# A change to a kernel

A Trainium2 kernel in raw Bass. Each change is traced through the code before it is run; then its result is given, and at the end why.

## The inputs

The reference program's inputs, by name, type and shape:

~~~text
x: float32 [16, 128, 256]
ctx_1024: float32 [16, 128, 256]
L0_attn_Wq: float32 [256, 1024]
L0_attn_Wk: float32 [256, 1024]
L0_attn_Wv: float32 [256, 1024]
L0_attn_Wg: float32 [256, 1024]
L0_attn_Wo: float32 [1024, 256]
L0_xattn_W: float32 [256, 256]
L0_ffn_gate_w: float32 [8, 256]
L0_ffn_down_w: float32 [8, 64, 256]
L0_ffn_down_b: float32 [8, 64]
L0_ffn_up_w: float32 [8, 256, 64]
L0_ffn_up_b: float32 [8, 256]
~~~

## The kernel

This version passes the check below. Parts that the changes do not touch are left out, as marked.

~~~python
from contextlib import ExitStack
import numpy as np
import concourse.bass as bass
from concourse import mybir
P = 128
F32 = mybir.dt.float32
F32R = mybir.dt.float32r
U32 = mybir.dt.uint32
ALU = mybir.AluOpType
ACT = mybir.ActivationFunctionType
AX = mybir.AxisListType.X
LN_EPS = 1e-5
NORM_EPS = 1e-12
TOPW_EPS = 1e-8
LEVELS = 7
BLOCK = 32
OUTER = LEVELS - 1
INNER = 5
KEEPS = INNER
CARRIES = OUTER - 1
def shape_constants(sequences):
    ident = np.eye(P, dtype=np.float32)
    s = np.arange(P)[:, None] % BLOCK
    t = np.arange(BLOCK)[None, :]
# ... lines 25 to 31 stand in the diff
    B, T, D = x.shape
    H = wq.shape[1] // P
    KC = D // P
    GB = 4
    NG = B // GB
    N = GB * T
    U = NG * H
    E = gateT.shape[1]
    BN = expert.shape[0] // E
    TOP_K = 2
    assert T == P and D == 256 and N == 512 and E == 8 and TOP_K * BN == P and H == 8
    with ExitStack() as stack:
        def sb(name, shape, dt=F32):
            return stack.enter_context(nc.sbuf_tensor(name, shape, dt))
        def bank(name):
            return stack.enter_context(nc.psum_tensor(name, [P, 512], F32))
        def sem(name):
            return stack.enter_context(nc.semaphore(name))
# ... lines 50 to 52 left out
        wo_sb = sb("wo_sb", [P, H, D])
        xw_sb = sb("xw_sb", [P, KC, D])
        gate_sb = sb("gate_sb", [P, KC, E])
        upb_sb = sb("upb_sb", [P, D])
        ident = sb("ident", [P, P])
        N_IN = GB * BLOCK
        owned = sb("owned", [P, INNER, N_IN])
        lanes = sb("lanes", [P, 2])
# ... lines 61 to 64 left out
        x_buf = sb("x_buf", [P, 2, GB, D])
        ctx_sb = sb("ctx_sb", [P, GB, D])
# ... lines 67 to 71 left out
        xn = sb("xn", [P, GB, D])
# ... lines 73 to 81 left out
        blocks = sb("blocks", [P, GB, BLOCK])
# ... lines 83 to 85 left out
        x_mid = sb("x_mid", [P, GB, D])
# ... lines 87 to 90 left out
        hidden = probs
# ... lines 92 to 96 left out
        gated = sb("gated", [P, KC, GB, E])
        logits = sb("logits", [P, GB, E])
        gate_max = sb("gate_max", [P, GB])
        gate_exp = sb("gate_exp", [P, GB, E])
        gate_sum = sb("gate_sum", [P, GB])
        top_val = sb("top_val", [P, GB, 8])
        top_idx = sb("top_idx", [P, GB, 8], U32)
        row_idx = sb("row_idx", [P, GB], U32)
        top_sum = sb("top_sum", [P, GB])
        top_w = sb("top_w", [P, GB, TOP_K])
        weight_k = sb("weight_k", [P, GB, TOP_K])
        weight_e = sb("weight_e", [P, GB])
        weight_col = sb("weight_col", [P, GB])
        sel = sb("sel", [P, GB, 2 * D + 1])
# ... lines 111 to 118 left out
        AT_NEAR, AT_FAR, AT_NORM = 0, 2 * BLOCK, 6 * BLOCK
        HALF = BLOCK // 2
# ... lines 121 to 128 left out
        g_mm, q_mm, k_mm, v_mm, norm_mm, level_mm, o_mm, oT_mm, wo_mm, tail_mm = (
            sem(n) for n in ("g_mm", "q_mm", "k_mm", "v_mm", "norm_mm", "level_mm", "o_mm", "oT_mm", "wo_mm",
                             "tail_mm"))
# ... lines 132 to 144 left out
        small, idx_set, weight_e_set, up_set, out_set = (
            sem(n) for n in ("small", "idx_set", "weight_e_set", "up_set", "out_set"))
        pool_mm = sem("pool_mm")
        half_mm, half_out, half_row, half_rstd = (
            (sem(n + "0"), sem(n + "1")) for n in ("half_mm", "half_out", "half_row", "half_rstd"))
        def tail_slot(n, place):
# ... lines 151 to 159 left out
            if place == "S" and h == 0 and 2 <= i < NG:
# ... lines 161 to 165 left out
            if place == "B" and h == 3 and i + 1 < NG:
# ... lines 167 to 171 left out
            if place == "B" and h == 7 and 0 <= t < NG - 2:
                found = [("downT", t, 0), ("downT", t, 1)]
            if place == "B" and h == 0 and 2 <= i < NG:
                found = [("up", i - 2, 0), ("up", i - 2, 1)]
            return found
        def fill_order():
# ... lines 178 to 191 left out
            t = NG - 1
            order.extend([("oT", U - 2), ("o", U - 1), ("downT", t - 1, 0), ("downT", t - 1, 1), ("oT", U - 1),
                          ("hid", t - 1, 0), ("up", t - 1, 0), ("up", t - 1, 1), ("gate", t, 0), ("gate", t, 1),
# ... lines 195 to 202 left out
        def freed_by(name):
            kind, n = name[0], name[1]
# ... lines 205 to 231 left out
        hidden_third = states[:, KC].rearrange("p (b t) -> p b t", b=GB)
        def up_home(b):
            if b == GB - 1:
                return ring_of(("gate", NG - 1, 1))[:, 0:D]
            return half_bank[b // 2][0][:, D * (b % 2):D * (b % 2) + D]
# ... lines 237 to 267 left out
        def _(sp):
# ... lines 269 to 276 left out
            def store(t, z):
                sp.wait_ge(out_set, 2 * t + z + 1)
                b = GB * t + 2 * z
                rows = x_mid if t < NG - 1 else last_rows
                sp.dma_start(out[b:b + 2].rearrange("b t d -> t b d"), rows[:, 2 * z:2 * z + 2]).then_inc(out_free, 16)
# ... lines 282 to 287 left out
            for dst, src in ((owned, owned_c), (lanes, lanes_c)):
                sp.dma_start(dst[:], src).then_inc(c_in, 16)
            sp.dma_start(wo_sb[:], wo.rearrange("(h p) n -> p h n", p=P)).then_inc(w_in, 16)
            load_x(1)
            for dst, src in ((xw_sb, xwT), (gate_sb, gateT)):
                sp.dma_start(dst[:], src.rearrange("(c p) n -> p c n", p=P)).then_inc(w_in, 16)
            sp.dma_start(upb_sb[:], up_b).then_inc(w_in, 16)
            load_ctxT(0)
            load_ctx(0)
            for i in range(1, NG):
                sp.wait_ge(tail_mm, TAIL["keys", i - 1, 1])
# ... lines 299 to 305 left out
                sp.wait_ge(tail_mm, TAIL["cross", i - 1, 1])
# ... lines 307 to 310 left out
            for m in range(2):
                sp.wait_ge(out_set, 2 * NG + m)
                sp.dma_start(out[B - 2 + m], last_rows[:, 2 + m]).then_inc(out_free, 16)
            sp.wait_ge(out_free, 16 * (2 * NG + 1))
        @block.gpsimd
        def _(pool):
# ... lines 317 to 335 left out
            def fetch_experts(t, sequences, k=0):
                pool.wait_ge(idx_set, t + 1 + k)
                if t < NG - 1:
                    positive(pool, out_set, 2 * t)
                for b in sequences:
                    nc.gpsimd.indirect_dma_start(
                        rows_of(t)[:, b], None, expert,
                        bass.IndirectOffsetOnAxis(ap=row_idx[:, b:b + 1], axis=0)).then_inc(sel_in[b // 2], 16)
# ... lines 344 to 365 left out
            for z, step in ((0, 1), (1, 1), (0, 2), (1, 2)):
                pool.wait_ge(half_row[z], AT_VAR if step == 1 else AT_VAR2)
# ... lines 368 to 372 left out
        def _(act):
# ... lines 374 to 432 left out
            def tail_to(dst, name, s):
                act.wait_ge(tail_mm, TAIL[name])
                nc.scalar.copy(dst, ring_of(name)[:]).then_inc(s, 1)
# ... lines 436 to 438 left out
            def probs_out(t):
                act.wait_ge(max_set, t + 1)
                src = ring_of(("scores", t, 0))
                for b in range(GB):
                    last = nc.scalar.activation(probs[:, b], src[:, T * b:T * b + T], ACT.Exp,
                                                bias=neg_max[:, b:b + 1], accum_out=prob_sum[:, b:b + 1])
                last.then_inc(probs_set, 1)
            def gate_exp_out(t, of=slice(0, GB), k=0):
                act.wait_ge(logits_set, t + 1 + k)
                nc.scalar.activation(gate_exp[:, of], logits[:, of], ACT.Exp).then_inc(gate_exp_set, 1)
            def downT_out(t, z):
                tail_to(downT[:, 2 * z:2 * z + 2].rearrange("p b c n -> p (b c n)"), ("downT", t, z), downT_set)
            def gelu(t):
                act.wait_ge(tail_mm, TAIL["hid", t, 0])
                src = ring_of(("hid", t, 0))
                for b in range(GB):
                    last = nc.scalar.activation((hidden_third if t == NG - 2 else hidden)[:, b], src[:, T * b:T * b + T], ACT.Gelu,
                                                bias=sel[:, b, 2 * D:2 * D + 1])
# ... lines 457 to 536 left out
            def half_probs(z):
                act.wait_ge(half_row[z], AT_NEG_MAX)
                for m in range(2):
                    b = 2 * z + m
                    last = nc.scalar.activation(probs[:, b], half_bank[z][0][:, T * m:T * m + T], ACT.Exp,
                                                bias=neg_max[:, b:b + 1], accum_out=prob_sum[:, b:b + 1])
# ... lines 543 to 547 left out
            def half_gelu(z):
                act.wait_ge(half_mm[z], MM_HID)
                for m in range(2):
                    b = 2 * z + m
                    nc.scalar.activation(hidden[:, b], half_bank[z][1][:, T * m:T * m + T], ACT.Gelu,
                                         bias=last_sel[:, b, 2 * D:2 * D + 1]).then_inc(half_out[z], 1)
# ... lines 554 to 565 left out
            nc.scalar.activation(gate_exp[:], logits[:], ACT.Exp, scale=1.0 / T).then_inc(gate_exp_set, 1)
# ... lines 567 to 572 left out
        def _(dve):
# ... lines 574 to 576 left out
            def ln_variance(name, src):
# ... lines 578 to 587 left out
                nc.vector.tensor_scalar(var_eps[:], mean_var[:, :, 1], LN_EPS, None, ALU.add).then_inc(ln_var, 1)
            def ln_normalize(name, src, read):
                dve.wait_ge(ln_rstd, NORM_AT[name] + 1)
                if read is not None:
                    dve.wait_ge(tail_mm, TAIL[read])
# ... lines 593 to 596 left out
            def decay(n, l):
# ... lines 598 to 602 left out
                if l < OUTER:
# ... lines 604 to 606 left out
                    nc.vector.tensor_tensor(halves(l, w, True), halves(l - 1, w, True), by, ALU.mult).then_inc(decayed, 1)
                else:
                    for operand, at, span in ((0, T - BLOCK, 2), (1, 0, 1)):
                        src, dst = (view(states, tile_q(m) + operand * N + at, [[T, GB], [1, BLOCK]])
# ... lines 611 to 622 left out
            def span_products(n):
                m = N // 2
                odd = view(alpha, 1, [[2, m]])
                nc.vector.tensor_tensor(odd, view(alpha, 0, [[2, m]]), odd, ALU.mult).then_inc(span_set, 1)
                for l in range(2, INNER + 1):
# ... lines 628 to 630 left out
                    nc.vector.tensor_tensor(spans[:, span_at(l):span_at(l) + m], view(src, at, [[2 * step, m]]),
                                            view(src, at + step, [[2 * step, m]]), ALU.mult).then_inc(span_set, 1)
            def q_decayed(n):
                dve.wait_ge(q_set, n + 1)
                dve.wait_ge(span_set, INNER * n + 1)
                nc.vector.tensor_tensor(view(states, tile_q(1), NATURAL), view(states, raw_q(n), ODD_LAST),
                                        view(alpha, 0, NATURAL), ALU.mult).then_inc(decayed, 1)
            def keep(n, k):
# ... lines 639 to 650 left out
                to = 2 ** k if k > 0 else 0
# ... lines 652 to 664 left out
            def v_scaled(n):
# ... lines 666 to 670 left out
                nc.vector.tensor_tensor(v_sb[:, pair % 2, 2 * half:2 * half + 2],
                                        ring_of(("v", n))[:].rearrange("p (b h v) -> p b h v", b=2, h=2), by,
                                        ALU.mult).then_inc(v_set, 1)
            def o_scaled(n):
# ... lines 675 to 677 left out
                nc.vector.tensor_tensor(o_sb[:], ring_of(("o", n))[:].rearrange("p (b v) -> p b v", b=GB),
                                        rnorm[:, (n - 1) % 4, 0:GB].unsqueeze(2).broadcast_to([P, GB, P]),
                                        ALU.mult).then_inc(o_set, 1)
            def residual(t):
                positive(dve, out_free, 16 * 2 * t)
                dve.wait_ge(x_in[t % 2], 16 * (t // 2 + 1))
                for z in range(2):
                    dve.wait_ge(wo_mm, 2 * t + z + 1)
                    nc.vector.tensor_tensor(x_mid[:, 2 * z:2 * z + 2], accs[z][:].rearrange("p (b d) -> p b d", b=2),
                                            x_buf[:, t % 2, 2 * z:2 * z + 2], ALU.add).then_inc(mid_set, 1)
                dve.wait_ge(mid_set, 2 * t + 2)
            def scores_max(t):
                dve.wait_ge(tail_mm, TAIL["scores", t, 0])
# ... lines 691 to 693 left out
                nc.vector.tensor_scalar(neg_max[:], row_max[:], -1.0, None, ALU.mult).then_inc(max_set, 1)
            def probs_rsum(t):
                dve.wait_ge(probs_set, t + 1)
                nc.vector.reciprocal(prob_rsum[:], prob_sum[:]).then_inc(rsum_set, 1)
            def cross_residual(t):
                dve.wait_ge(rsum_set, t + 1)
                for z in range(2):
                    dve.wait_ge(tail_mm, TAIL["cross", t, z])
                    src = ring_of(("cross", t, z))
                    for m in range(2):
                        b = 2 * z + m
                        ins = nc.vector.scalar_tensor_tensor(
                            out=x_mid[:, b], in0=src[:, D * m:D * m + D], scalar=prob_rsum[:, b:b + 1],
                            in1=x_mid[:, b], op0=ALU.mult, op1=ALU.add)
                    ins.then_inc(cross_set, 1)
# ... lines 709 to 713 left out
            def pool_rows(t):
                dve.wait_ge(x3T_set, KC * (t + 1))
                nc.vector.tensor_reduce(pooled[:], rowsT[:].rearrange("p c (b t) -> p c b t", b=GB), AX,
                                        ALU.add).then_inc(pooled_set, 1)
            def gate_products(t, of=slice(0, GB)):
                count = of.stop - of.start
                positive(dve, logits_in, t)
                nc.vector.tensor_tensor(gated[:, :, of], pooled[:, :, of].unsqueeze(3).broadcast_to([P, KC, count, E]),
                                        gate_sb[:].unsqueeze(2).broadcast_to([P, KC, count, E]),
                                        ALU.mult).then_inc(gated_set, 1)
            def gate_logits(t, of=slice(0, GB), k=0):
                count = of.stop - of.start
                dve.wait_ge(tail_mm, TAIL["gate", t, k])
                nc.vector.tensor_scalar(logits[:, of].rearrange("p b e -> p (b e)"),
                                        ring_of(("gate", t, k))[:, 0:count * E], 1.0 / T, None,
                                        ALU.mult).then_inc(logits_in, 1)
# ... lines 730 to 736 left out
            def link(ins, plain=False):
                ins.then_inc(small, 1)
                steps[0] += 1
                (wait_first if plain else dve.wait_ge)(small, steps[0])
            def choose(t, of=slice(0, GB), k=0):
# ... lines 742 to 747 left out
                for b in range(of.start, of.stop):
                    ins = nc.vector.max(top_val[:, b], gate_exp[:, b])
                link(ins, True)
                for b in range(of.start, of.stop):
                    ins = nc.vector.max_index(top_idx[:, b], top_val[:, b], gate_exp[:, b])
# ... lines 753 to 755 left out
                for j in range(TOP_K):
                    of_k = slice(BN * j, BN * j + BN)
                    ins = nc.vector.tensor_scalar(row_idx[of_k, of], top_idx[of_k, of, j], float(BN), lanes[of_k, 0:1],
                                                  ALU.mult, ALU.add)
                ins.then_inc(idx_set, 1)
            def choice_weights(t, of=slice(0, GB)):
                count = of.stop - of.start
                link(nc.vector.tensor_tensor(top_sum[:, of], top_val[:, of, 0], top_val[:, of, 1], ALU.add))
                link(nc.vector.tensor_scalar(top_sum[:, of], top_sum[:, of], TOPW_EPS, None, ALU.add))
                link(nc.vector.reciprocal(top_sum[:, of], top_sum[:, of]))
                nc.vector.tensor_scalar(weight_k[:, of], top_idx[:, of, 0:TOP_K], lanes[:, 1:2], None, ALU.is_equal)
                link(nc.vector.tensor_tensor(top_w[:, of], top_val[:, of, 0:TOP_K],
                                             top_sum[:, of].unsqueeze(2).broadcast_to([P, count, TOP_K]), ALU.mult))
                for j in range(TOP_K):
                    of_k = slice(BN * j, BN * j + BN)
                    nc.vector.tensor_copy(weight_col[of_k, of], top_w[of_k, of, j])
                link(nc.vector.tensor_tensor(weight_k[:, of], weight_k[:, of], top_w[:, of], ALU.mult))
                nc.vector.tensor_tensor(weight_e[:, of], weight_k[:, of, 0], weight_k[:, of, 1],
                                        ALU.add).then_inc(weight_e_set, 1)
            def weigh_up(t, of=slice(0, GB)):
# ... lines 776 to 778 left out
                dve.wait_ge(weight_e_set, t + 1)
                up = rows_of(t)[:, of, D:2 * D]
                nc.vector.tensor_tensor(up, up, weight_col[:, of].unsqueeze(2).broadcast_to([P, of.stop - of.start, D]),
                                        ALU.mult).then_inc(up_set, 1)
            def last_residual(t, of=(0, 1)):
                for z in of:
                    dve.wait_ge(tail_mm, TAIL["up", t, z])
                    two = slice(2 * z, 2 * z + 2)
                    nc.vector.tensor_tensor(x_mid[:, two], ring_of(("up", t, z))[:].rearrange("p (b d) -> p b d", b=2),
                                            x_mid[:, two], ALU.add).then_inc(out_set, 1)
            def tail_part(n, place):
# ... lines 790 to 794 left out
                if at == (0, "end") and i >= 2:
                    last_residual(i - 2)
# ... lines 797 to 811 left out
                if i + 1 < NG:
# ... lines 813 to 819 left out
                if t >= 0:
                    if at == (4, "late"):
                        ln_normalize(("cross", t), x_mid, ("xT", i + 1, 1) if i + 1 < NG else ("x2T", t, 1))
# ... lines 823 to 830 left out
                    if at == (6, "end"):
                        choice_weights(t)
# ... lines 833 to 883 left out
            weigh_up(NG - 2)
            o_scaled(U - 1)
            def done(ins, z):
                ins.then_inc(half_row[z], 1)
            def half_sum(z, step):
                dve.wait_ge(half_mm[z], MM_WO if step == AT_MID else MM_AV)
                two = slice(2 * z, 2 * z + 2)
                if step == AT_MID:
                    done(nc.vector.tensor_tensor(last_rows[:, two], half_bank[z][0][:].rearrange("p (b d) -> p b d", b=2),
                                                 last_rows[:, two], ALU.add), z)
                else:
                    dve.wait_ge(half_row[z], AT_RSUM)
                    for m in range(2):
                        b = 2 * z + m
                        ins = nc.vector.scalar_tensor_tensor(
                            out=last_rows[:, b], in0=half_bank[z][0][:, D * m:D * m + D], scalar=prob_rsum[:, b:b + 1],
                            in1=last_rows[:, b], op0=ALU.mult, op1=ALU.add)
                    done(ins, z)
            def half_variance(z, step):
                two = slice(2 * z, 2 * z + 2)
                dve.wait_ge(half_row[z], step)
                for b in (2 * z, 2 * z + 1):
                    ins = nc.vector.bn_stats(stats[:, b], last_rows[:, b])
                done(ins, z)
                dve.wait_ge(half_row[z], step + 1)
                for b in (2 * z, 2 * z + 1):
                    ins = nc.vector.bn_aggr(mean_var[:, b], stats[:, b])
                done(ins, z)
                dve.wait_ge(half_row[z], step + 2)
                done(nc.vector.tensor_scalar(var_eps[:, two], mean_var[:, two, 1], LN_EPS, None, ALU.add), z)
            def half_xn(z, count):
                dve.wait_ge(half_rstd[z], count)
                for b in (2 * z, 2 * z + 1):
                    ins = nc.vector.tensor_scalar(xn[:, b], last_rows[:, b], mean_var[:, b, 0:1], rstd[:, b:b + 1],
                                                  ALU.subtract, ALU.mult)
                done(ins, z)
            def half_max(z):
                two = slice(2 * z, 2 * z + 2)
# ... lines 922 to 924 left out
                dve.wait_ge(half_row[z], AT_MAX)
                done(nc.vector.tensor_scalar(neg_max[:, two], row_max[:, two], -1.0, None, ALU.mult), z)
            def half_rsum(z):
                two = slice(2 * z, 2 * z + 2)
                dve.wait_ge(half_out[z], TO_PROBS)
                done(nc.vector.reciprocal(prob_rsum[:, two], prob_sum[:, two]), z)
            def half_gated(z):
                of = pair[z]
                dve.wait_ge(pool_mm, z + 1)
                nc.vector.tensor_tensor(gated[:, :, of],
                                        view(ring_of(("gate", t, z)), 0, [[2, KC], [1, 2], [0, E]]),
                                        gate_sb[:].unsqueeze(2).broadcast_to([P, KC, 2, E]),
                                        ALU.mult).then_inc(gated_set, 1)
            def half_choose(z):
                dve.wait_ge(tail_mm, TAIL["gate", t, z])
                sums = ring_of(("gate", t, z))
                for m in range(2):
                    ins = nc.vector.max(top_val[:, 2 * z + m], sums[:, E * (m + 1):E * (m + 2)])
                link(ins, True)
                for m in range(2):
                    ins = nc.vector.max_index(top_idx[:, 2 * z + m], top_val[:, 2 * z + m],
                                              sums[:, E * (m + 1):E * (m + 2)])
                link(ins)
                dve.wait_ge(sel_in[z], 16 * 2 * t)
                for j in range(TOP_K):
                    of_k = slice(BN * j, BN * j + BN)
                    ins = nc.vector.tensor_scalar(row_idx[of_k, pair[z]], top_idx[of_k, pair[z], j], float(BN),
                                                  lanes[of_k, 0:1], ALU.mult, ALU.add)
                ins.then_inc(idx_set, 1)
            def choice_probs():
                nc.vector.tensor_tensor(logits[:], top_val[:], top_val[:, :, 0:1].broadcast_to([P, GB, E]),
                                        ALU.subtract).then_inc(logits_set, 1)
                last_residual(t - 1, (1,))
                dve.wait_ge(gate_exp_set, t + 1)
                link(nc.vector.tensor_reduce(gate_sum[:], gate_exp[:], AX, ALU.add))
                link(nc.vector.reciprocal(gate_sum[:], gate_sum[:]))
                link(nc.vector.tensor_tensor(top_val[:], gate_exp[:],
                                             gate_sum[:].unsqueeze(2).broadcast_to([P, GB, E]), ALU.mult))
            def half_last():
                dve.wait_ge(half_mm[0], MM_UP + 1)
                two = slice(0, 2)
                nc.vector.tensor_tensor(last_rows[:, two], half_bank[0][0][:].rearrange("p (b d) -> p b d", b=2),
                                        last_rows[:, two], ALU.add).then_inc(out_set, 1)
                for m in range(2):
                    dve.wait_ge(half_mm[1], MM_UP + m)
                    nc.vector.tensor_tensor(last_rows[:, 2 + m], up_home(2 + m), last_rows[:, 2 + m],
                                            ALU.add).then_inc(out_set, 1)
            t = NG - 1
            pair = (slice(0, 2), slice(2, 4))
            half_sum(0, AT_MID)
            half_variance(0, AT_MID)
            half_sum(1, AT_MID)
            half_xn(0, 1)
            half_variance(1, AT_MID)
            half_xn(1, 1)
            half_max(0)
            half_max(1)
            half_rsum(0)
            half_sum(0, AT_SUM2)
            half_variance(0, AT_SUM2)
            half_rsum(1)
            half_sum(1, AT_SUM2)
            half_xn(0, 2)
            half_variance(1, AT_SUM2)
            half_gated(0)
            last_residual(t - 1, (0,))
            half_xn(1, 2)
            half_choose(0)
            half_gated(1)
            half_choose(1)
            choice_probs()
            choice_weights(t)
            weigh_up(t, pair[0])
            weigh_up(t, pair[1])
            half_last()
        @block.tensor
        def _(pe):
            mm = nc.tensor.matmul
            PARTS = ((HI, HI), (HI, LO), (LO, HI))
            filled = [0]
            def fill(name):
                j = filled[0]
                assert ORDER[j] == name
                filled[0] += 1
                if j >= 4:
                    s, value = freed_by(ORDER[j - 4])
                    pe.wait_ge(s, value)
                return ring[j % 4]
            def project(w, name):
                n = name[1]
                i, h = divmod(n, H)
                dst = fill(name)
                if h == 0:
                    pe.wait_ge(xT_lo, KC * (i + 1))
                for c in range(KC):
                    for k, (a, b) in enumerate(PARTS):
                        last = mm(dst[:], w[:, a, c, P * h:P * h + P], xnT[:, i % 2, b, c],
                                  start=(c == 0 and k == 0), stop=(c == KC - 1 and k == 2))
                return last
            def project_v(n):
                i, h = divmod(n, H)
                pair, half = h // 2, h % 2
                dst = fill(("v", n))
                for k in range(2):
                    b = 2 * half + k
                    for c in range(KC):
                        for part, (a, w) in enumerate(PARTS):
                            last = mm(dst[:, 2 * P * k:2 * P * k + 2 * P], xnT[:, i % 2, a, c, T * b:T * b + T],
# ... lines 1033 to 1035 left out
            def block_products(left, right, queries, at, row, columns):
                for b in range(GB):
                    for r in range(T // BLOCK):
                        start = T * b + BLOCK * r
                        to = at + b * row
                        last = mm(lo_bank[BLOCK * r:BLOCK * r + BLOCK, to:to + columns], view(states, left + start, [[1, BLOCK]]),
                                  view(states, right + start, queries), start=True, stop=True)
                return last
            def levels(n, run):
# ... lines 1045 to 1051 left out
                for l in run:
# ... lines 1053 to 1058 left out
                    elif l == 1:
                        last = block_products(tile_k(1), raw_q(n) + 2, [[tile_q(1) - raw_q(n), 2], [4, 8], [1, 2]],
                                              HALF, ROW, BLOCK)
                    elif l < INNER:
                        last = block_products(tile_k(l), tile_q(l) + w, [[2 * w, BLOCK // (2 * w)], [1, w]],
                                              level_at(l), HALF, HALF)
                    elif l == INNER:
                        for b in range(GB):
                            m, col = b % 2, AT_NEAR + w * (b // 2)
                            for s in (0, 2 * BLOCK):
                                row = s + BLOCK * m
                                last = mm(hi_bank[row:row + BLOCK, col:col + w],
                                          view(states, tile_k(l) + T * b + s, [[1, BLOCK]]),
                                          view(states, tile_q(l) + T * b + s + w, [[1, w]]), start=True, stop=True)
                    else:
                        for b in range(GB):
                            m, col = b % 2, AT_FAR + w * (b // 2)
                            for s, of in ((0, l), (BLOCK, l - 1)):
                                row = s + 2 * BLOCK * m
                                last = mm(hi_bank[row:row + BLOCK, col:col + w],
                                          view(states, tile_k(of) + T * b + s, [[1, BLOCK]]),
                                          view(states, tile_q(l - 1) + T * b + w,
                                               [[tile_q(l) - tile_q(l - 1) + BLOCK, 2], [1, BLOCK]]),
                                          start=True, stop=True)
                    last.then_inc(level_mm, 1)
            def norms(m):
# ... lines 1085 to 1089 left out
                for a in range(2):
                    if (a == 0 and m < -1) or (a == 1 and m + 2 >= U):
                        continue
                    for b in range(GB):
                        for r in range(T // BLOCK):
                            at, to = T * b + BLOCK * r, AT_NORM + GB * a + b
                            last = mm(hi_bank[BLOCK * r:BLOCK * r + BLOCK, to:to + 1], squares[:, a, at:at + BLOCK],
                                      ones[:], start=True, stop=True)
                last.then_inc(norm_mm, 1)
            def attend(n):
                dst = fill(("o", n))
# ... lines 1101 to 1104 left out
                for b in range(GB):
                    last = mm(dst[:, P * b:P * b + P], attnT[:, b], v_sb[:, n // 2 % 2, b, n % 2], start=True, stop=True)
                last.then_inc(o_mm, 1)
            def attend_transposed(n):
                dst = fill(("oT", n))
                pe.wait_ge(o_set, n + 1)
                for b in range(GB):
                    last = nc.tensor.transpose(dst[:, P * b:P * b + P], o_sb[:, b], ident[:])
                last.then_inc(oT_mm, 1)
            def output_projection(n):
# ... lines 1115 to 1120 left out
                for b in range(GB):
                    z, m = b // 2, b % 2
                    last = mm(accs[z][:, D * m:D * m + D], oT_sb[:, n % 2, T * b:T * b + T], wo_sb[:, h],
                              start=(h == 0 and m == 0), stop=(h == H - 1 and m == 1))
                    if h == H - 1 and m == 1:
                        last.then_inc(wo_mm if i < NG - 1 else half_mm[z], 1)
            def transposed(name):
                dst = fill(name)
                c = name[2]
                for b in range(GB):
                    last = nc.tensor.transpose(dst[:, T * b:T * b + T], xn[:, b, P * c:P * c + P], ident[:])
                return last
            def scores(t):
                dst = fill(("scores", t, 0))
                pe.wait_ge(x2T_set, KC * (t + 1))
                pe.wait_ge(keys_set, KC * (t + 1))
                for b in range(GB):
                    for c in range(KC):
                        last = mm(dst[:, T * b:T * b + T], rowsT[:, c, T * b:T * b + T], projT[:, c, b],
                                  start=(c == 0), stop=(c == KC - 1))
                return last
            def probs_transposed(t):
                dst = fill(("probsT", t, 0))
                pe.wait_ge(probs_set, t + 1)
                for b in range(GB):
                    last = nc.tensor.transpose(dst[:, T * b:T * b + T], probs[:, b], ident[:])
                return last
            def cross(t, z):
                dst = fill(("cross", t, z))
                pe.wait_ge(probsT_set, t + 1)
                pe.wait_ge(ctx_in, 16 * (t + 1))
                for m in range(2):
                    b = 2 * z + m
                    last = mm(dst[:, D * m:D * m + D], probsT[:, b], ctx_sb[:, b], start=True, stop=True)
                return last
            def gate(t, of=slice(0, GB), k=0):
                dst = fill(("gate", t, k))
                pe.wait_ge(gated_set, t + 1 + k)
                count = of.stop - of.start
                for c in range(KC):
                    last = mm(dst[:, 0:count * E], ones[:].broadcast_to([P, P]),
                              gated[:, c, of].rearrange("p b e -> p (b e)"), start=(c == 0), stop=(c == KC - 1))
                return last
            def cross_keys(i, j):
                dst = fill(("keys", i, j))
                pe.wait_ge(ctxT_in, 16 * KC * (i + 1))
                for c in range(KC):
                    last = mm(dst[:], xw_sb[:, c, P * j:P * j + P], ctxT_sb[:, c].rearrange("p b t -> p (b t)"),
                              start=(c == 0), stop=(c == KC - 1))
                return last
            def down_transposed(t, z):
                dst = fill(("downT", t, z))
                pe.wait_ge(sel_in[z], 16 * 2 * (t + 1))
                for m in range(2):
                    for c in range(KC):
                        to = (KC * m + c) * P
                        last = nc.tensor.transpose(dst[:, to:to + P], rows_of(t)[:, 2 * z + m, P * c:P * c + P], ident[:])
                return last
            def hidden_units(t):
                dst = fill(("hid", t, 0))
                pe.wait_ge(downT_set, 2 * (t + 1))
                for b in range(GB):
                    for c in range(KC):
# ... lines 1184 to 1189 stand in the diff
                pe.wait_ge(up_set, t + 1)
# ... lines 1191 to 1197 stand in the diff
                for name in tail_slot(n, place):
                    kind, t, k = name
                    if kind in ("x2T", "xT", "x3T"):
                        pe.wait_ge(ln_out, NORM_AT[{"x2T": "mid", "xT": "x", "x3T": "cross"}[kind], t] + 1)
                        last = transposed(name)
                    elif kind == "scores":
                        last = scores(t)
                    elif kind == "probsT":
                        last = probs_transposed(t)
                    elif kind == "cross":
                        last = cross(t, k)
                    elif kind == "gate":
                        last = gate(t)
                    elif kind == "keys":
                        last = cross_keys(t, k)
                    elif kind == "downT":
                        last = down_transposed(t, k)
                    elif kind == "hid":
                        last = hidden_units(t)
                    else:
                        last = up_projection(t, k)
                    last.then_inc(tail_mm, 1)
            pe.wait_ge(ident_in, 16)
            pe.wait_ge(consts_set, 1)
            pe.wait_ge(ln_out, 1)
            for c in range(KC):
                transposed(("xT", 0, c)).then_inc(tail_mm, 1)
            pe.wait_ge(w_split, 1)
            project(wk_sb, ("k", 0)).then_inc(k_mm, 1)
            pe.wait_ge(w_split, 2)
            project(wg_sb, ("g", 0)).then_inc(g_mm, 1)
            norms(-2)
            pe.wait_ge(w_split, 3)
            project(wq_sb, ("q", 0)).then_inc(q_mm, 1)
            project(wk_sb, ("k", 1)).then_inc(k_mm, 1)
            norms(-1)
            pe.wait_ge(w_split, 4)
            for n in range(U):
                tail_part(n, "S")
# ... lines 1237 to 1258 left out
            t = NG - 1
            output_projection(U - 2)
            attend(U - 1)
            for z in range(2):
                down_transposed(t - 1, z).then_inc(tail_mm, 1)
            attend_transposed(U - 1)
            output_projection(U - 1)
            def half_transposed(z, step):
                pe.wait_ge(half_row[z], AT_XN if step == MM_X2T else AT_XN2)
                for c in range(KC):
                    for m in range(2):
                        to = 2 * T * c + T * m
                        last = nc.tensor.transpose(half_bank[z][1][:, to:to + T], xn[:, 2 * z + m, P * c:P * c + P],
                                                   ident[:])
                last.then_inc(half_mm[z], 1)
            def half_scores(z):
                pe.wait_ge(half_out[z], TO_X2T)
                for m in range(2):
                    b = 2 * z + m
                    for c in range(KC):
                        last = mm(half_bank[z][0][:, T * m:T * m + T], lastT[:, c, T * b:T * b + T], projT[:, c, b],
# ... lines 1280 to 1286 left out
            def half_context(z):
                pe.wait_ge(half_out[z], TO_PT)
                for m in range(2):
                    b = 2 * z + m
                    last = mm(half_bank[z][0][:, D * m:D * m + D], probsT[:, b], ctx_sb[:, b], start=True, stop=True)
                last.then_inc(half_mm[z], 1)
            def half_pooled(z):
                dst = fill(("gate", t, z))
                pe.wait_ge(half_row[z], AT_XN2)
                for c in range(KC):
                    for m in range(2):
                        last = mm(dst[:, 2 * c + m:2 * c + m + 1], xn[:, 2 * z + m, P * c:P * c + P], ones[:],
                                  start=(c == 0 and m == 0), stop=(c == KC - 1 and m == 1))
                last.then_inc(pool_mm, 1)
            def half_gate(z):
                dst = ring_of(("gate", t, z))
                pe.wait_ge(gated_set, t + 1 + z)
                for c in range(KC):
                    last = mm(dst[:, E:3 * E], ones[:].broadcast_to([P, P]),
                              gated[:, c, 2 * z:2 * z + 2].rearrange("p b e -> p (b e)"),
                              start=(c == 0), stop=(c == KC - 1))
                return last
            pe.wait_ge(ctx_in, 16 * NG)
            pe.wait_ge(keys_set, KC * NG)
            third_home = {}
            def third_up(b, product):
                z, m = b // 2, b % 2
                if m == 0 and product == 0:
                    third_home[z] = fill(("up", t - 1, z))
                    pe.wait_ge(gelu_set, t)
# ... lines 1317 to 1323 stand in the diff
                        last.then_inc(tail_mm, 1)
            def clock_kept(count):
                j = filled[0]
                s, value = freed_by(ORDER[j - 4])
                pe.wait_ge(s, value)
                for _ in range(count):
                    mm(ring[j % 4][:, 0:D], ident[:], xw_sb[:, 0], start=True, stop=True)
            hidden_units(t - 1).then_inc(tail_mm, 1)
            clock_kept(2)
            half_transposed(0, MM_X2T)
            third_up(0, 0)
            half_scores(0)
            half_transposed(1, MM_X2T)
            third_up(0, 1)
            half_scores(1)
            half_probsT(0)
            third_up(1, 0)
            half_context(0)
            half_probsT(1)
            third_up(1, 1)
            half_context(1)
            for b in (2, 3):
                for product in range(2):
                    third_up(b, product)
            half_pooled(0)
            half_transposed(0, MM_X3T)
            half_gate(0).then_inc(tail_mm, 1)
            clock_kept(1)
            half_pooled(1)
            half_transposed(1, MM_X3T)
            half_gate(1).then_inc(tail_mm, 1)
            clock_kept(8)
            def half_bias(z):
                pe.wait_ge(weight_e_set, t + 1)
                pe.wait_ge(half_row[z], AT_SUM2)
                for m in range(2):
# ... lines 1360 to 1367 stand in the diff
                for m in range(2):
                    b = 2 * z + m
                    for c in range(KC):
                        last = mm(half_bank[z][1][:, T * m:T * m + T], downT[:, b, c], lastT[:, c, T * b:T * b + T],
                                  start=(c == 0), stop=(c == KC - 1))
                last.then_inc(half_mm[z], 1)
            def half_up(z):
                pe.wait_ge(up_set, t + 1 + z)
                for m in range(2):
                    b = 2 * z + m
                    pe.wait_ge(half_out[z], TO_GELU + m)
                    mm(up_home(b), hidden[:, b], last_sel[:, b, D:2 * D],
                       start=False, stop=(m == 1 or z == 1)).then_inc(half_mm[z], 1)
            half_bias(0)
            down_transposed(t, 0).then_inc(tail_mm, 1)
            half_bias(1)
            half_hidden(0)
            down_transposed(t, 1).then_inc(tail_mm, 1)
            half_up(0)
            half_hidden(1)
            half_up(1)
def kernel(x, ctx_1024, L0_attn_Wq, L0_attn_Wk, L0_attn_Wv, L0_attn_Wg, L0_attn_Wo, L0_xattn_W,
           L0_ffn_gate_w, L0_ffn_down_w, L0_ffn_down_b, L0_ffn_up_w, L0_ffn_up_b):
    import concourse.bacc as bacc
    from concourse.bass_utils import run_bass_kernel_spmd
    E, BN, D = L0_ffn_down_w.shape
    ident, owned, lanes = shape_constants(4)
    expert = np.concatenate([L0_ffn_down_w, np.transpose(L0_ffn_up_w, (0, 2, 1)),
                             np.expand_dims(L0_ffn_down_b, 2)], axis=2)
    arrays = {
        "x": x,
        "ctx": ctx_1024,
        "ctxT": np.transpose(ctx_1024, (0, 2, 1)),
        "wq": L0_attn_Wq, "wk": L0_attn_Wk, "wv": L0_attn_Wv, "wg": L0_attn_Wg, "wo": L0_attn_Wo,
# ... lines 1402 to 1408 stand in the diff
    nc = bacc.Bacc("TRN2", target_bir_lowering=False, num_devices=1)
    args = [nc.dram_tensor(name, a.shape, mybir.dt.from_np(a.dtype), kind="ExternalInput").ap()
            for name, a in arrays.items()]
    out = nc.dram_tensor("out_dram", x.shape, F32, kind="ExternalOutput").ap()
    decoder_kernel(nc, *args, out)
    r = run_bass_kernel_spmd(nc, [arrays], core_ids=[0])
    return r.results[0]["out_dram"]
~~~

## The check

Each version is built for the chip and then run in the instruction-level simulator with its race detector on. The run must end, and the outputs must be finite and agree with the reference within bounds. A version can fail by a data race, a semaphore race, a deadlock, NaN or inf, wrong values, a read of memory that it has not written, or a refusal by the build. The simulator fills memory that was never written with NaN and refuses most reads of bytes that still belong to an earlier tile.

## Change 1, to the kernel above

~~~diff
--- before.py
+++ after.py
@@ -25,7 +25,7 @@
     owned = [(s == t) | ((t % 2 == 1) & (s == t - 1))]
     owned += [((s >> (l + 1)) == (t >> (l + 1))) & ((s >> l) % 2 == 0) & ((t >> l) % 2 == 1) for l in range(1, INNER)]
     owned = np.stack([np.tile(m, (1, sequences)) for m in owned], axis=1).astype(np.float32)
-    lanes = np.stack([np.arange(P) % (P // 2), np.arange(P)], axis=1).astype(np.float32)
+    lanes = np.stack([np.arange(P) % (P // 2), np.arange(P) % BLOCK], axis=1).astype(np.float32)
     return ident, owned, lanes
 def decoder_kernel(nc, x, ctx, ctxT, wq, wk, wv, wg, wo, xwT, gateT, expert, up_b,
                    ident_c, owned_c, lanes_c, out):
@@ -1184,6 +1184,9 @@
                         last = mm(dst[:, T * b:T * b + T], downT[:, b, c], rowsT[:, c, T * b:T * b + T],
                                   start=(c == 0), stop=(c == KC - 1))
                 return last
+            def bias(to, b, start):
+                rows = slice(BLOCK * b, BLOCK * b + BLOCK)
+                mm(to, weight_e[rows, b:b + 1].broadcast_to([BLOCK, P]), upb_sb[rows], start=start, stop=False)
             def up_projection(t, z):
                 dst = fill(("up", t, z))
                 pe.wait_ge(gelu_set, t + 1)
@@ -1191,7 +1194,7 @@
                 for m in range(2):
                     b = 2 * z + m
                     to = dst[:, D * m:D * m + D]
-                    mm(to, weight_e[:, b:b + 1].broadcast_to([P, P]), upb_sb[:], start=True, stop=False)
+                    bias(to, b, True)
                     last = mm(to, (hidden_third if t == NG - 2 else hidden)[:, b], sel[:, b, D:2 * D], start=False, stop=True)
                 return last
             def tail_part(n, place):
@@ -1317,7 +1320,7 @@
                     pe.wait_ge(up_set, t)
                 to = third_home[z][:, D * m:D * m + D]
                 if product == 0:
-                    mm(to, weight_e[:, b:b + 1].broadcast_to([P, P]), upb_sb[:], start=True, stop=False)
+                    bias(to, b, True)
                 else:
                     last = mm(to, hidden_third[:, b], sel[:, b, D:2 * D], start=False, stop=True)
                     if m == 1:
@@ -1360,8 +1363,7 @@
                     b = 2 * z + m
                     if b == GB - 1:
                         pe.wait_ge(idx_set, t + 2)
-                    mm(up_home(b), weight_e[:, b:b + 1].broadcast_to([P, P]), upb_sb[:],
-                       start=(m == 0 or b == GB - 1), stop=False)
+                    bias(up_home(b), b, m == 0 or b == GB - 1)
             def half_hidden(z):
                 pe.wait_ge(downT_set, 2 * t + 1 + z)
                 pe.wait_ge(half_out[z], TO_X3T)
@@ -1402,7 +1404,7 @@
         "xwT": np.transpose(L0_xattn_W),
         "gateT": np.transpose(L0_ffn_gate_w),
         "expert": np.reshape(expert, (E * BN, 2 * D + 1)),
-        "up_b": np.pad(L0_ffn_up_b, ((0, P - E), (0, 0))),
+        "up_b": np.tile(np.pad(L0_ffn_up_b, ((0, BLOCK - E), (0, 0))), (P // BLOCK, 1)),
         "ident_c": ident, "owned_c": owned, "lanes_c": lanes,
     }
     arrays = {name + "_dram": np.ascontiguousarray(a) for name, a in arrays.items()}
~~~

### Trace

1. The diff, hunk by hunk.
- Hunk 1: `lanes[:, 1]` becomes `np.arange(P) % BLOCK`. It touches `lanes` and, through `choice_weights`, `weight_k` and `weight_e`.
- Hunk 2: new `bias(to, b, start)`, a matmul over partitions `32b:32b+32` of `weight_e` and `upb_sb`, K = 32 instead of 128.
- Hunk 3: `up_projection` calls `bias(to, b, True)` into ring bank `("up", t, z)`.
- Hunk 4: `third_up` calls `bias(to, b, True)` into `third_home[z]`.
- Hunk 5: `half_bias` calls `bias(up_home(b), b, m == 0 or b == GB - 1)`, into `half_bank[z][0]` or the ring bank of `("gate", NG-1, 1)`.
- Hunk 6: `up_b` is padded to 32 rows and tiled four times, shape [128, 256].
No semaphore, wait or allocation changes.

2. Does the bias keep its value? `weight_k[:, of]` is `is_equal(top_idx[:, of, 0:TOP_K], lanes[:, 1:2])`, multiplied by `top_w`, and the two columns are added into `weight_e`. The gate matmul uses `ones[:].broadcast_to([P, P])` as stationary operand, so `top_idx` and `top_w` are equal on all partitions. Before, partition p held the weight of expert p for p < 8 and zero elsewhere. Now partition p holds the weight of expert p % 32 when p % 32 < 8. `upb_sb` row p holds `up_b[p % 32]` for p % 32 < 8 and zero otherwise.
- b = 0, rows 0..31: weights on 0..7 meet bias rows 0..7.
- b = 2, rows 64..95: partitions 64..71 carry experts 0..7, and so do `upb_sb` rows 64..71.
- b = 3, rows 96..127: the same on 96..103.
Each sum is Σ_e w_e · up_b[e], counted once. The values hold.

3. Does another reader of `lanes` see the new column? `choose` and `half_choose` read `lanes[of_k, 0:1]`, column 0, which is still `arange(P) % 64`. `weight_col` is copied from `top_w`, not from `weight_k`. Among the printed lines only the three replaced matmuls read `weight_e`, so the four-fold repeat is never summed over all 128 partitions.

4. Are the operands written and legal? `np.pad` gives [32, 256], and the tile by `P // BLOCK` = 4 gives [128, 256], which fills `upb_sb` [128, 256] in one DMA on `w_in`. `weight_e[:, of]` is written on all 128 partitions. `lhsT` is [32, 128], `rhs` is [32, 256], both start at partition 32b, and the output is [128, 256] fp32 from partition 0, within one bank. The Trainium skill, "TensorE: Matmul & The Clock Gate", gives the tile row as the start partition of `lhsT`/`rhs`, at 0/32/64/96. The positions (0,0), (32,0), (64,0) and (96,0) fit, so nothing printed points to a refusal.

5. Are the inputs ordered? `up_projection` waits `up_set >= t + 1`. `weigh_up` waits `weight_e_set >= t + 1` before the instruction that raises `up_set`, which orders the write of `weight_e` before the bias. `third_up` waits `up_set >= t` for group t − 1, and `half_bias` waits `weight_e_set >= t + 1`. The new reads are subsets of the old ones under those waits. The wait on `w_in` for `upb_sb` is in lines left out.

6. Accumulation flags. In `up_projection`, bias(b) with `start=True` clears the bank's bits on the four quadrants that its 128 output partitions cover and writes columns `D*m..`; the next matmul adds. For m = 1 the clear comes after group m = 0 has ended, so only bits are lost. In `half_bias(0)`, b = 0 starts in columns 0..255, and b = 1 with `start=False` finds clear bits in columns 256..511 and overwrites. M stays 128, so the cleared region is what it was.

7. What is new is the row tile. The Trainium skill, "PSUM — Partial Sum Buffer", states that different row tiles cannot access one PSUM bank at the same time and that software has to synchronise them. It adds that two TensorE writes from different row tiles of one tiling mode into one bank × quadrant raise the collision error at four or more fp32 columns per matmul. Matmuls start and end in program order, but those in distinct row groups run concurrently, starting a few nanoseconds apart. Every bias writes all four quadrants, 256 columns wide. The question is which neighbours on TensorE share a bank with no wait between them.

8. `up_projection`, z = 0: bias(0) on rows 0..31, full matmul, bias(1) on rows 32..63, full matmul, all into `dst`. For z = 1 the rows are 64..95 and 96..127. The full matmul between the two biases uses all 128 rows and so overlaps both row groups; the two 32-row tiles are not adjacent. For a 32-row tile beside a full-array matmul in one bank, the Trainium skill does not say. No wait stands between them, so this stays a possible earlier report of the same kind.

9. `third_up`: the order is (0,0), other work, (0,1), (1,0), other work, (1,1), then (2,0), (2,1), (3,0), (3,1). Each pair of biases in one bank has the full matmul of product 1 between them. For b = 0 and 1 there are also waits on `half_out` and `half_row` in between. This is the same case as step 8.

10. `half_bias(0)`, by hand. The waits `weight_e_set >= t + 1` and `half_row[0] >= AT_SUM2` stand before the loop.
- m = 0: b = 0, `up_home(0)` = `half_bank[0][0][:, 0:256]`, rows 0..31.
- m = 1: b = 1, `up_home(1)` = `half_bank[0][0][:, 256:512]`, rows 32..63.
The only wait inside the loop is under `if b == GB - 1`, that is b = 3, so it does not fire. `bias` attaches no `then_inc`, so no wait could refer to the completion of the first matmul. Two back-to-back K = 32 matmuls, row tiles 0 and 1 of one tiling mode, write one bank on all quadrants. Disjoint columns do not help, since the guard is by bank and not by address. Before the change both were full-array matmuls, for which queue order sufficed. This is a bank conflict, built into the instruction stream.

11. `half_bias(1)`: b = 2 goes to `half_bank[1][0][:, 0:256]` on rows 64..95. b = 3 goes to `ring_of(("gate", NG - 1, 1))[:, 0:256]` on rows 96..127, after `pe.wait_ge(idx_set, t + 2)`. The banks differ, so these tiles may overlap freely. That wait also follows the reads of `sums` in `half_choose(1)`, through `link`.

12. Counts and space. No increment is added or removed, so every wait is met by the same value as before and no cycle arises. SBUF and PSUM allocations keep their sizes.

13. Weighing. Values, shapes, flags and semaphores hold (steps 2 to 6, 11, 12). The fault is in `half_bias(0)`: `bias(up_home(0), 0, True)` and `bias(up_home(1), 1, False)` write `half_bank[0][0]` from different row tiles with nothing ordering them, on every schedule. The mixed pairs of steps 8 and 9 could be reported earlier, as the same kind of fault. The forecast is a PSUM bank conflict, reported as a data race; a pass would need the detector to treat TensorE queue order as sufficient across row tiles.

Verdict before the run: it fails with a data race (chance of passing: 27 in 100).

### Result

The version failed with a data race.

~~~text
PsumBankConflict: PSUM bank conflict (core 0): PE WRITE(ring1) and the earlier PE WRITE(ring1) both use PSUM bank 5, partitions 0-31, and nothing orders them: the earlier instruction is PE instruction #2977 and engine PE is only synchronized with PE instructions through #2914. PSUM collision: two Tensor Engine matmuls from different row tiles (stationary operands at SBUF partitions 0 and 32, tiling mode 32x128) write the same PSUM bank quadrant (partitions 0-127 and 0-127) without ordering. The PE array runs different row tiles of one tiling mode concurrently; on trn2 this is NRT error 1004 (PSUM_COLLISION) at 4 or more fp32 columns per matmul and silently wrong sums at 1-2 columns.
Prior Instruction I-8476 :  PE Matmult wait:S[up_set]>=1 out=[dt.float32@ring1_set:[[512, 128], [1, 256]]] in=[dt.float32@upb_sb_set:[[256, 32], [1, 256]], dt.float32@weight_e_set:[[4, 32], [0, 128]]] start_tensor_calc=True stop_tensor_calc=False tile_size=(32, 128) tile_position=(0, 0) 
Current Instruction I-8478 :  PE Matmult out=[dt.float32@ring1_set+256:[[512, 128], [1, 256]]] in=[dt.float32@upb_sb_set+8192:[[256, 32], [1, 256]], dt.float32@weight_e_set+129:[[4, 32], [0, 128]]] start_tensor_calc=True stop_tensor_calc=False tile_size=(32, 128) tile_position=(32, 0) 
~~~

## Trying a fix

The message names I-8476 and I-8478, both into `ring1`, bank 5: the biases of b = 0 and b = 1 in `up_projection(t, 0)`, with weights starting at partitions 0 and 32. Step 8 looked at this pair and found the full matmul between them; that matmul carries no wait, and PE is synchronized only through #2914 while the earlier write is #2977. The line `rows = slice(BLOCK * b, BLOCK * b + BLOCK)` set it off. It does the same for z = 1, in `third_up`, and in `half_bias(0)`. A repair has to give all biases of one bank the same row tile. Banks hold pairs b // 2, and every 32-row block holds the same operands, so indexing by b // 2 mends all callers in one place.

~~~diff
--- before.py
+++ after.py
@@ -1186,5 +1186,5 @@
                 return last
             def bias(to, b, start):
-                rows = slice(BLOCK * b, BLOCK * b + BLOCK)
+                rows = slice(BLOCK * (b // 2), BLOCK * (b // 2) + BLOCK)
                 mm(to, weight_e[rows, b:b + 1].broadcast_to([BLOCK, P]), upb_sb[rows], start=start, stop=False)
             def up_projection(t, z):
~~~

Biases 0 and 1 now use rows 0 to 31, biases 2 and 3 rows 32 to 63, so no bank receives two different 32-row tiles within one use. A ring bank reused by another pair is filled only after the wait of `freed_by`. Values, counts and space stay as they were. The remaining risk is a 32-row tile beside a full matmul in one bank; the report passed over that pair, so a pass is likely. Chance of passing: 90 in 100.

The patched version passed the check.

The run confirms that one row tile per bank pair satisfies the check; it did not test the callers apart, nor was the patched version run on a chip. The patch cures the fault and keeps K = 32, but gives up row tiles 2 and 3, and with them the separate row tiles that b = 2 and b = 3 had in `half_bias(1)`, where their banks differ. The same row tile was not the only repair, as "has to" says: a wait on the earlier bias's completion or separate banks would also meet the rule. "Banks hold pairs b // 2" fails in `half_bias(1)`: `up_home(3)` is a ring bank of its own. The forecast's wait of `freed_by` rests partly on left-out lines.

## Why change 1 failed

The Trainium skill, "PSUM — Partial Sum Buffer", has the deciding rule: different row tiles of one tiling mode must not write one bank × quadrant unsynchronised. Before the change every bias was a full-array matmul, so no bank received two row tiles and queue order was enough. A full-array matmul in between does not count as ordering in the check. On a chip, the adjacent pair in `half_bias(0)` would collide by that page (not run).

The trace in hindsight. The trace had the right rule but put its weight on a later pair. Step 7 decided it and holds. Step 10 applied it to `half_bias(0)`, a real fault by that rule which the failing run never reached; in the patched version b = 0 and 1 both use rows 0..31 there. The run stopped in `up_projection`, the place of step 8. Step 8 asked about a 32-row tile beside a full-array matmul, whereas the check paired the two biases and took the matmul between them as no ordering.

Step 9 is false in part: it puts `third_up(1, 0)` straight after `third_up(0, 1)`, but `half_scores(1)` and `half_probsT(0)` stand between them. `half_scores(1)` waits on `half_out[1]`, which likely follows `half_transposed(1, MM_X2T)`, issued after the first bias. So "the same case as step 8", and "in `third_up`" in the section on the fix, hold clearly only for b = 2 and 3. The failing run did not reach them.

To carry over. When a change shrinks a matmul to a 32-row slice of its operands, list every matmul of the same tiling mode that writes the same PSUM bank and quadrant with its stationary operand in another row tile, including those with a full-array matmul in between. Each such pair needs a wait that covers the earlier one's completion or an explicit drain between them, the same row tile, or separate banks or quadrants.
